# A change to a kernel

A Trainium2 kernel in raw Bass. Each change is traced through the code before it is run; then its result is given, and at the end why.

## The inputs

From the reference program:

~~~python
kernel_name = 'mk_gnn_preln_d4_gnn_r8_1a58f6'
~~~

The reference program's inputs, by name, type and shape:

~~~text
x: float32 [1250, 512]
src: int32 [40000]
dst: int32 [40000]
edge_attr_20: float32 [40000, 20]
edge_attr_4: float32 [40000, 4]
edge_type_32: int32 [40000]
edge_weight: float32 [40000]
edge_weight1: float32 [40000, 1]
L0_gnn_bases: float32 [8, 512, 512]
L0_gnn_w_comp: float32 [32, 8]
L0_gnn_h_bias: float32 [512]
L1_gnn_W1: float32 [512, 512]
L1_gnn_b1: float32 [512]
L1_gnn_W2: float32 [512, 512]
L1_gnn_b2: float32 [512]
L2_gnn_w_in2f_s: float32 [128, 32]
L2_gnn_w_in2f_v: float32 [128, 32]
L2_gnn_W1: float32 [20, 32]
L2_gnn_b1: float32 [32]
L2_gnn_W2: float32 [32, 192]
L2_gnn_b2: float32 [192]
L2_gnn_w_f2o1_s: float32 [64, 128]
L2_gnn_w_f2o1_v: float32 [64, 128]
L2_gnn_w_f2o2_s: float32 [128, 128]
L2_gnn_w_f2o2_v: float32 [128, 128]
L3_gnn_label: int32 [1]
L3_gnn_W1_l: float32 [512, 512]
L3_gnn_W1_r: float32 [512, 512]
L3_gnn_b1: float32 [512]
L3_gnn_W2_l: float32 [512, 512]
L3_gnn_W2_r: float32 [512, 512]
L3_gnn_b2: float32 [512]
~~~

## The kernel

This version passes the check below. Parts that the changes do not touch are left out, as marked.

~~~python
import concourse.bass as bass
from concourse import mybir
from contextlib import ExitStack
P = 128
NODES, FEAT, EDGES = 1250, 512, 40000
BLOCKS = -(-NODES // P)
LAST = NODES - (BLOCKS - 1) * P
HALF = BLOCKS // 2
KIN = FEAT // P
CHUNKS = 320
REAL_CHUNKS = -(-EDGES // P)
TAIL = EDGES - (REAL_CHUNKS - 1) * P
BASES, RELS = 8, 32
WIN = 16
WINDOWS = -(-NODES // WIN)
DSTP = WINDOWS * WIN
AWIN = WIN * BLOCKS
FULL_QUADS = REAL_CHUNKS // 4
REST = REAL_CHUNKS - 4 * FULL_QUADS
RING = 8
QUAD = 4
LAPS = REAL_CHUNKS // (4 * RING)
STEPS = 81
PLACES = STEPS * QUAD
RADIALS = -(-STEPS // QUAD)
SLOTS = RADIALS * QUAD * QUAD * P
ROW = 32
ZROW = 128
FILLS = 6
YCOL, RCUT, DSTC, SRCC = 20, 24, 25, 26
RAD, HID = 20, 32
MSG = 256
PADDST = 4096
LOG2 = 0.6931471805599453
IS3 = 3.0 ** -0.5
EPS = 1e-5
NEAR = 31
RING_H = 4
UPPER_FIRST = [9, 5, 6, 7, 8, 0, 1, 2, 3, 4]
ETS = 8
SLICES = CHUNKS // QUAD // ETS
assert EDGES // P + BLOCKS <= PLACES
def rows(n):
    return P if n < BLOCKS - 1 else LAST
class Count:
    def __init__(self):
        self.n = 0
    def up(self):
        self.n = self.n + 1
        return 1
def graph_layers(nc, src, dst, dst_next, etype, norm, attr, x, bases, w_comp, h_bias, g_w1, g_b1, g_w2, g_b2,
# ... lines 52 to 56 left out
    ALU, ACT = mybir.AluOpType, mybir.ActivationFunctionType
    h_rows = nc.dram_tensor("h_rows", (NODES, FEAT), f32).ap()
    x1_rows = nc.dram_tensor("x1_rows", (HALF * P, FEAT), f32).ap()
    slots = nc.dram_tensor("slots", (SLOTS, ROW), f32).ap()
    u_rows = nc.dram_tensor("u_rows", (NODES, P), f32).ap()
    ctx = ExitStack()
    with ctx:
        def sb(scope, name, shape, dt):
            return scope.enter_context(nc.sbuf_tensor(name, shape, dt))
        def sem(name):
            return ctx.enter_context(nc.semaphore(name))
        ident = sb(ctx, "ident", [P, P], f32)
        ones = sb(ctx, "ones", [P, P], f32)
# ... lines 70 to 76 left out
        win_i = sb(ctx, "win_i", [1, CHUNKS], i32)
# ... lines 78 to 86 left out
        deg = sb(ctx, "deg", [P, BLOCKS], f32)
        dis = sb(ctx, "dis", [P, BLOCKS], f32)
        inv = sb(ctx, "inv", [P, BLOCKS], f32)
# ... lines 90 to 128 left out
        base_t = sb(part, "base_t", [P, KIN, FEAT], f32)
        xt = sb(part, "xt", [P, 2, FEAT], f32)
# ... lines 131 to 136 left out
        sort_t = cnt[:, :, :].rearrange("p s d -> p (s d)").bitcast(f32)
        run_sum, place, blk_f, slot_f, blk_i, in_blk = (sort_t[:, CHUNKS * i:CHUNKS * (i + 1)] for i in range(6))
        blk_i, in_blk = blk_i.bitcast(i32), in_blk[:, 0:CHUNKS // 2].bitcast(bf16)
        x_low = [xt[:, 0, :], xt[:, 1, :]] + [z[:, 2, m, 0:FEAT] for m in range(2, 5)]
        bias0 = z[:, 2, 5, 0:FEAT]
        deg_part = [z[:, 3, 0, 0:HALF * P], z[:, 3, 1, 0:NODES - HALF * P]]
        x_high = [z[:, 0, j, 0:FEAT] for j in range(5)]
# ... lines 144 to 162 left out
        wb = sb(late, "wb", [P, KIN, FEAT], f32)
        b_a = sb(late, "b_a", [P, FEAT], f32)
        b_b = sb(late, "b_b", [P, FEAT], f32)
# ... lines 166 to 172 left out
        py = sb(late, "py", [P, 2, QUAD, 2 * HID], f32)
# ... lines 174 to 192 left out
        w1_t = [xt[:, 0, :], xt[:, 1, :], z[:, 3, 4, 0:FEAT], z[:, 3, 5, 0:FEAT]]
        ps_all = ctx.enter_context(nc.psum_tensor("ps", [P, 8, 512], f32))
        ps = [ps_all[:, i, :] for i in range(8)]
        acc = ps_all[:, 3:8, :].rearrange("p i n -> p (i n)")
        def semaphores(names):
            return [sem(n) for n in names.split()]
        ld_tab, ld_wc, ld_bias, st_h, st_zero, ld_w12, st_u, ld_mp, ld_mq, ld_x1 = semaphores(
            "ld_tab ld_wc ld_bias st_h st_zero ld_w12 st_u ld_mp ld_mq ld_x1")
        ld_x = semaphores("ld_xp0 ld_xp1 ld_xp2 ld_xp3 ld_xp4")
        ld_et, ld_norm, row_ok, sel_ok, et_ok, et_pe, wc_ok = semaphores(
            "ld_et ld_norm row_ok sel_ok et_ok et_pe wc_ok")
        ld_base = semaphores("ld_base0 ld_base1 ld_base2 ld_base3")
        ld_xl, ld_xz, ld_xh, st_x = semaphores("ld_xl ld_xz ld_xh st_x")
        ld_att, st_att = semaphores("ld_att0 ld_att1"), semaphores("st_att0 st_att1")
        ld_at = semaphores("ld_at0 ld_at1")
        st_o = semaphores("st_o0 st_o1")
        gathered = [sem(f"gathered{i}") for i in range(RING)]
        u_in = [sem(f"u_in{i}") for i in range(QUAD)]
        const, zero_ok, cnt_in, hit_ok, g_o, ga_o, z_zero, z_zero_a, et_hot, win_out, win_pe, cnt_pe, coef_pe, coef_ok, fit_ok = semaphores(
            "const zero_ok cnt_in hit_ok g_o ga_o z_zero z_zero_a et_hot win_out win_pe cnt_pe coef_pe coef_ok fit_ok")
        ln_stat, ln_std, ln_rs, ln_h = semaphores("ln_stat ln_std ln_rs ln_h")
        idx_ok, spread_ok, z_pe, z_add = semaphores("idx_ok spread_ok z_pe z_add")
        g_idx, g_gath, g_spread, g_pe, g_add, edges_done = semaphores(
            "g_idx g_gath g_spread g_pe g_add edges_done")
        in_ok, rank_pe, rank_ok, cnt_zero = semaphores("in_ok rank_pe rank_ok cnt_zero")
        hot_ok, a_pe, a_add, ga_hot, ga_pe, ga_add, cnt_done = semaphores(
            "hot_ok a_pe a_add ga_hot ga_pe ga_add cnt_done")
        tile_pe, half_pe, o_free, o_done, att_ok = semaphores(
            "tile_pe half_pe o_free o_done att_ok")
        adj_act, adj_ok, deg_pe, deg_ok, deg_sq, dis_ok, bias_ok = semaphores(
            "adj_act adj_ok deg_pe deg_ok deg_sq dis_ok bias_ok")
        h_row, tr_pe, ht_ok, lin_pe, hi_ok, agg_pe, pr_pe, out_ok = semaphores(
            "h_row tr_pe ht_ok lin_pe hi_ok agg_pe pr_pe out_ok")
        u_pe, u_ev, t_pe, t_act, h_pe, h_act, h_ok, w_pe, y_ok, p_ok, v_ok, m_ok, m_pe, agg_ok, pre_ok = semaphores(
            "u_pe u_ev t_pe t_act h_pe h_act h_ok w_pe y_ok p_ok v_ok m_ok m_pe agg_ok pre_ok")
        q_t, q_ev, q_o, q_act, q_ok, q_pe, q_x = semaphores("q_t q_ev q_o q_act q_ok q_pe q_x")
        dve_o, act_o = semaphores("dve_o act_o")
        ld_w1, ld_mu, ld_w3, ld_w4, ld_w5, ld_next, split_ok = semaphores("ld_w1 ld_mu ld_w3 ld_w4 ld_w5 ld_next split_ok")
        COUNTS = (HALF + 3, HALF + 1)
        TURN = (5, 4)
        LOW_COUNTS = (BASES * KIN - BLOCKS) * COUNTS[0]
        assert LOW_COUNTS % QUAD == 0 and CHUNKS - LOW_COUNTS <= BASES * KIN * COUNTS[1]
        REAL_QUADS = -(-REAL_CHUNKS // QUAD)
        ATT_DONE = [16 * len([t for t in range(REAL_CHUNKS) if t // QUAD % 2 == par]) for par in range(2)]
        def steps(eng, n, first, last, body, skip=0):
            for i in range(skip, first):
                body(i)
            with eng.Fori(first, n - last) as i:
                body(i)
            for i in range(n - last, n):
                body(i)
        def valid(st):
            return not isinstance(st, int) or 0 <= st < STEPS
        def message_steps(eng, body):
            for st in range(-QUAD, 8):
                body(st, st // QUAD, st % 2, st % 8)
            with eng.Fori(1, STEPS // 8) as i:
                for s8 in range(8):
                    body(i * 8 + s8, i * 2 + s8 // QUAD, s8 % 2, s8)
            for st in range(STEPS // 8 * 8, STEPS):
                body(st, st // QUAD, st % 2, st % 8)
        def more(r):
            return not isinstance(r, int) or r < RADIALS
        def loaded(r, rpar):
            return (r - rpar) * 8 + 16
        def lap16(st, s):
            return 2 * (st - s) + 16 * (s // 8) + 16
        def in_reg(eng, value):
            return value if isinstance(value, int) else eng.to_reg(value)
        def after(eng, s, value):
            if not isinstance(value, int) or value > 0:
                eng.wait_ge(s, value)
# ... lines 265 to 290 left out
            def attributes(g, par, lap):
                after(sp, st_att[par], 16 * QUAD * lap)
                sp.dma_start(att[:, par, :, :], attr[:, bass.ds(g * QUAD, QUAD), :]).then_inc(ld_att[par], 16)
            def attribute_pair(i):
                for par in range(2):
                    attributes(2 * i + par, par, i)
# ... lines 297 to 308 left out
            def sorted_quad(qn, par):
                if not isinstance(qn, int) or qn >= 2:
                    sp.wait_ge(u_in[QUAD - 1], 64 * (qn - 1))
                    sp.wait_ge(t_pe, qn - 1)
                    sp.wait_ge(y_ok, qn - 1)
                sp.dma_start(at[:, par, :, :, :].rearrange("p s c w -> p (s c w)"),
                             slots[bass.ds(qn * QUAD * QUAD * P, QUAD * QUAD * P), :].rearrange(
                                 "(p t) w -> p (t w)", p=P)).then_inc(ld_at[par], 16)
# ... lines 317 to 329 left out
            def sorted_pair(i):
                for par in range(2):
                    sorted_quad(2 * i + par, par)
# ... lines 333 to 344 left out
        def _(act):
            def normed_rows(k, i, n, src_t, to):
                r = rows(n)
                act.wait_ge(ln_rs, BLOCKS * k + i + 1)
                return nc.scalar.activation(to, src_t[0:r, n, :], ACT.Relu, bias=nmr[0:r, n:n + 1], scale=rstd[0:r, n:n + 1])
            def std_of(k, i, n):
                r = rows(n)
                act.wait_ge(ln_stat, BLOCKS * k + i + 1)
                nc.scalar.activation(std[0:r, n:n + 1], mv[0:r, n, 1:2], ACT.Sqrt, bias=epsb[0:r, :]).then_inc(ln_std, 1)
            def row_slot(q, n):
                after(act, tr_pe, q - RING_H + 1)
                return hr[0:rows(n), q % RING_H, :]
            def evacuate_transposed(q, n):
                r = rows(n)
                act.wait_ge(tr_pe, q + 1)
                nc.scalar.activation(ht[:, :, n * P:n * P + r],
                                     ps[TURN[q % 2]][:, :].rearrange("p (k c) -> p k c", k=KIN)[:, :, 0:r], ACT.Copy)\
                    .then_inc(ht_ok, 1)
            def upper_part(p, n, scale=1.0):
                r = rows(n)
                act.wait_ge(lin_pe, p + 1)
                nc.scalar.activation(hs[0:r, n, :], ps[6 + p % 2][0:r, :], ACT.Copy, scale=scale).then_inc(hi_ok, 1)
            act.wait_ge(const, 1)
            def clear(to, n):
                nc.scalar.activation(to, epsb[:, :].to_broadcast([P, n]), ACT.Copy, scale=0.0).then_inc(z_zero_a, 1)
            clear(zk[3][:, BLOCKS * FEAT:BASES * DSTP], BASES * DSTP - BLOCKS * FEAT)
            clear(zk[2][:, 0:BASES * DSTP // 2], BASES * DSTP // 2)
# ... lines 372 to 377 left out
            act.wait_ge(st_h, 16 * BLOCKS)
            clear(x_in.rearrange("p n f -> p (n f)"), BLOCKS * FEAT)
            act.wait_ge(edges_done, 1)
            for m in range(2):
                act.dma_start(x_low[m], x[m * P:(m + 1) * P, :]).then_inc(ld_xl, 16)
            def base_tile(use, k):
                if use:
                    act.wait_ge(tile_pe, (use - 1) * KIN + k + 1)
                act.dma_start(base_t[:, k, :], bases[use % BASES, k * P:(k + 1) * P, :]).then_inc(ld_base[k], 16)
            for use in range(BASES + 1):
                for k in range(KIN):
                    base_tile(use, k)
            act.wait_ge(half_pe, 1)
            for m in range(2, HALF):
                act.dma_start(x_low[m], x[m * P:(m + 1) * P, :]).then_inc(ld_xz, 16)
            act.dma_start(bias0, h_bias.to_broadcast([P, FEAT])).then_inc(ld_bias, 16)
            for m in range(HALF, BLOCKS):
                act.dma_start(x_high[m - HALF][0:rows(m), :], x[m * P:m * P + rows(m), :]).then_inc(ld_xh, 16)
            for m in range(HALF):
                act.wait_ge(o_done, m + 1)
                act.dma_start(x1_rows[m * P:(m + 1) * P, :], x_low[m]).then_inc(st_x, 16)
            for use in range(BASES + 1, 2 * BASES):
                for k in range(KIN):
                    base_tile(use, k)
                if use == BASES + 2:
                    act.wait_ge(st_x, 16 * HALF)
                    for k in range(KIN):
                        act.dma_start(w1_t[k], g_w1[k * P:(k + 1) * P, :]).then_inc(ld_w1, 16)
            act.wait_ge(deg_ok, 1)
            nc.scalar.activation(dis[:, :], deg[:, :], ACT.Sqrt, bias=1.0).then_inc(deg_sq, 1)
            act.wait_ge(half_pe, 2)
            act.dma_start(xs[:, 0:HALF, :], x1_rows.rearrange("(n p) f -> p n f", p=P)).then_inc(ld_x1, 16)
            act.dma_start(wb[:, :, :], g_w2.rearrange("(k p) f -> p k f", p=P)).then_inc(ld_w12, 16)
            for t, w in ((b_a, g_b1), (b_b, g_b2)):
                act.dma_start(t[:, :], w.to_broadcast([P, FEAT])).then_inc(ld_w12, 16)
            for i in range(BLOCKS + 4):
                if i < BLOCKS:
                    std_of(1, i, UPPER_FIRST[i])
# ... lines 416 to 420 left out
                if 5 <= i < BLOCKS:
                    act.wait_ge(o_done, BLOCKS)
                    nc.scalar.activation(adj[:, i, :], cnt[:, i, 0:NODES], ACT.Copy).then_inc(adj_act, 1)
                if i >= 4:
                    n = UPPER_FIRST[i - 4]
                    act.wait_ge(dis_ok, 1)
                    upper_part(i - 4, n, dis[0:rows(n), n:n + 1])
            act.wait_ge(adj_ok, BLOCKS)
            act.dma_start(ws_t[:, :], m_ws).then_inc(ld_mu, 16)
            act.dma_start(wv_t[:, :], m_wv).then_inc(ld_mu, 16)
            for n in range(BLOCKS + 1):
# ... lines 432 to 649 left out
        def _(pe):
# ... lines 651 to 656 left out
            def spread_types(i):
                j, half = i // 2, i % 2
                mm(ps[3 + half][:, :], et_sel[:, j, :, :].rearrange("p q r -> p (q r)"), et_b[:, half * 4 * P:(half + 1) * 4 * P],
                   start=True, stop=True).then_inc(et_pe, 1)
# ... lines 661 to 680 left out
            def add_edges(bank, h_slot, s_of):
                for k in range(KIN):
                    last = mm(bank[:, k * P:(k + 1) * P], gath[:, h_slot, k * P:(k + 1) * P],
                              s_of.rearrange("p b d -> p (b d)"), start=True, stop=True)
                return last
            def edge_ring(i, first, chunks=RING):
                for slot in range(chunks):
                    if slot % QUAD == 0:
                        pe.wait_ge(spread_ok, i * 2 + slot // QUAD + 1)
                    pe.wait_ge(gathered[slot], i * 16 + 16)
                    if not first:
                        pe.wait_ge(z_add, i * RING + slot - RING + 2)
                    add_edges(ps[slot], slot, spread[:, slot // QUAD, slot % QUAD, :, :]).then_inc(z_pe, 1)
# ... lines 694 to 705 left out
                def transpose_rows(q, n, vectors=False):
                    r = rows(n)
                    pe.wait_ge(h_row, q + 1)
                    after(pe, ht_ok, q - 1)
                    bank, h = ps[TURN[q % 2]], hr[0:r, q % RING_H, :]
                    for k in range(KIN):
                        part = h[:, k - 1 + P:FEAT:3] if vectors and k else h[:, k * P:(k + 1) * P]
                        last = nc.tensor.transpose(bank[:, k * P:k * P + r], part, ident[0:r, 0:r])
                    last.then_inc(tr_pe, 1)
                def product(p, q, n, w):
                    r = rows(n)
                    pe.wait_ge(ht_ok, q + 1)
                    after(pe, split_ok, p - 1)
                    for k in range(KIN):
                        last = mm(ps[6 + p % 2][0:r, :], ht[:, k, n * P:n * P + r], w[k], start=(k == 0), stop=(k == KIN - 1))
                    last.then_inc(lin_pe, 1)
# ... lines 722 to 732 left out
                def weight(t):
                    return [t[:, k, :] for k in range(KIN)]
# ... lines 735 to 782 left out
                def load_places(ap):
                    return nc.values_load_multi_w_load_instructions(
                        ap, engines=[mybir.EngineType.PE], min_val=0, max_val=MSG * (BLOCKS - 1),
                        skip_runtime_bounds_check_because="counted on the chip")[1]
# ... lines 787 to 880 left out
            def rank(k):
                pe.wait_ge(in_ok, k + 1)
                mm(ps[5][:, 0:CHUNKS], below[:, :], in_blk, start=True, stop=True)
                mm(ps[6][:, 0:CHUNKS], ones_b[:, :], in_blk, start=True, stop=True).then_inc(rank_pe, 1)
            def count(t):
                pe.wait_ge(hot_ok, t + 1)
                if t >= 2:
                    pe.wait_ge(a_add, t)
                mm(ps[5 + t % 2][:, 0:AWIN], hot_s[:, t % QUAD, :], hot_d[:, t % QUAD, :], start=True, stop=True)\
                    .then_inc(a_pe, 1)
            def degrees():
                pe.wait_ge(cnt_done, 1)
                for n in range(BLOCKS):
                    r = rows(n)
                    part_of, a = deg_part[n // HALF], n % HALF * P
                    last = mm(ps[7][0:r, n:n + 1], part_of[:, a:a + r], ones[:, 0:1], start=True, stop=True)
                last.then_inc(deg_pe, 1)
            def base_products(between):
                pe.wait_ge(edges_done, 1)
                for half in range(2):
                    for b in range(BASES):
                        for k in range(KIN):
                            use = half * BASES + b
                            pe.wait_ge(ld_base[k], 16 * (use + 1))
                            for j in range(HALF):
                                n = half * HALF + j
                                if half and b == 0 and k == 0:
                                    pe.wait_ge(o_free, j + 1)
                                if use == 2 * BASES - 1 and k == KIN - 1 and j == 0:
                                    degrees()
                                last = mm(ps[j][0:rows(n), :], z[:, k, b, n * P:n * P + rows(n)], base_t[:, k, :],
                                          start=(b == 0 and k == 0), stop=(b == BASES - 1 and k == KIN - 1))
                                if j == HALF - 1:
                                    last.then_inc(tile_pe, 1)
                                between((use * KIN + k) * HALF + j)
                    mm(ps[5 if half else 7][0:1, 2 * BLOCKS:2 * BLOCKS + 1], ones[:, 0:1], ones[:, 0:1], start=True, stop=True)\
                        .then_inc(half_pe, 1)
            def rank_and_count(i):
                tile, j = i // HALF, i % HALF
                if tile < BLOCKS:
                    if j == HALF - 1:
                        rank(tile)
                    return
                half = tile // (BASES * KIN)
                t = LOW_COUNTS + (tile - BASES * KIN) * COUNTS[1] if half else (tile - BLOCKS) * COUNTS[0]
                for c in range(t + j * COUNTS[half] // HALF, t + (j + 1) * COUNTS[half] // HALF):
                    if c < REAL_CHUNKS:
                        count(c)
            with pe.If(fit == 1):
                base_products(rank_and_count)
                layers(hs, hl, adj)
            with pe.Else():
                for k in range(BLOCKS):
                    rank(k)
                with pe.Fori(0, REAL_CHUNKS) as c:
                    with pe.Fori(0, WINDOWS) as k:
                        pe.wait_ge(ga_hot, c * WINDOWS + k + 1)
                        mm(ps[5][:, 0:AWIN], hot_s[:, 0, :], hot_d[:, 0, :], start=True, stop=True).then_inc(ga_pe, 1)
                base_products(lambda i: None)
                layers(hs[:, :, :].bitcast(f32), hl[:, :, :].bitcast(f32), adj_any)
        @block.vector
        def _(dve):
            v = nc.vector
            n_v = Count()
            def layernorm(k, src_t, ready, between=None, order=range(BLOCKS)):
                at_stat, at_std = {}, {}
                def stats(i):
                    if i < BLOCKS:
                        n = order[i]
                        ready(n)
                        v.bn_stats(stat6[0:rows(n), n, :], src_t[0:rows(n), n, :]).then_inc(dve_o, n_v.up())
                        at_stat[i] = n_v.n
                    if 1 <= i < BLOCKS + 1:
                        n, r = order[i - 1], rows(order[i - 1])
                        dve.wait_ge(dve_o, at_stat[i - 1])
                        v.bn_aggr(mv[0:r, n, :], stat6[0:r, n, :]).then_inc(ln_stat, 1)
                for i in range(BLOCKS + 3):
                    stats(i)
                    if between:
                        between(i)
                    if 2 <= i < BLOCKS + 2:
                        n, r = order[i - 2], rows(order[i - 2])
                        dve.wait_ge(ln_std, BLOCKS * k + i - 1)
                        v.reciprocal(rstd[0:r, n:n + 1], std[0:r, n:n + 1]).then_inc(dve_o, n_v.up())
                        at_std[i - 2] = n_v.n
                    if 3 <= i < BLOCKS + 3:
                        n, r = order[i - 3], rows(order[i - 3])
                        dve.wait_ge(dve_o, at_std[i - 3])
                        v.scalar_tensor_tensor(nmr[0:r, n:n + 1], mv[0:r, n, 0:1], -1.0, rstd[0:r, n:n + 1],
                                               ALU.mult, ALU.mult).then_inc(ln_rs, 1)
# ... lines 971 to 1041 left out
            def beside(i):
                if i == 2:
                    split_weights()
                if i >= 3:
                    coefficients(i - 3)
# ... lines 1047 to 1049 left out
            def load4(ap, most):
                return nc.values_load_multi_w_load_instructions(
                    ap, engines=[mybir.EngineType.DVE], min_val=0, max_val=most,
                    skip_runtime_bounds_check_because="clamped or counted on the chip")[1]
            def make_hit(g, par):
                v.tensor_tensor(hit[:, par, :, :], iota_w[:, :].unsqueeze(1).broadcast_to([P, QUAD, WIN]),
                                offs[:, bass.ds(g * QUAD, QUAD)].unsqueeze(2).broadcast_to([P, QUAD, WIN]),
                                ALU.is_equal).then_inc(hit_ok, 1)
            def make_spread(g, par):
                dve.wait_ge(hit_ok, g + 1)
                v.tensor_tensor(spread[:, par, :, :, :],
                                hit[:, par, :, :].unsqueeze(2).broadcast_to([P, QUAD, BASES, WIN]),
                                coef[:, bass.ds(g * QUAD, QUAD), :].unsqueeze(3).broadcast_to([P, QUAD, BASES, WIN]),
                                ALU.mult).then_inc(spread_ok, 1)
            def add_chunk(t, bank, w):
                dve.wait_ge(z_pe, t + 1)
                dve.wait_ge(z_add, t + 1)
                zw = z[:, :, :, bass.ds(w, WIN)]
                v.tensor_tensor(zw, zw, bank[:, :].rearrange("p (k b d) -> p k b d", k=KIN, b=BASES), ALU.add)\
                    .then_inc(z_add, 1)
            def add_quad(g, par, further, chunks=QUAD):
                w = load4(win_i[0:1, bass.ds(g * QUAD, QUAD)], DSTP - WIN)
                for q in range(chunks):
                    if q == 3 and further:
                        dve.wait_ge(z_pe, g * QUAD + QUAD)
                        make_spread(g + 2, par)
                    add_chunk(g * QUAD + q, ps[par * QUAD + q], w[q])
                    if q == 0 and further:
                        make_hit(g + 2, par)
# ... lines 1079 to 1123 left out
            for k in range(BLOCKS):
# ... lines 1125 to 1130 left out
                v.tensor_scalar(sized_i[:, 0:1], run_sum[:, CHUNKS - 1:CHUNKS], P - 1.0, None, ALU.add)\
                    .then_inc(dve_o, n_v.up())
                v.tensor_tensor(place, run_sum, ps[6][:, 0:CHUNKS], ALU.subtract).then_inc(dve_o, n_v.up())
                dve.wait_ge(dve_o, n_v.n - 1)
                v.tensor_scalar(sized_i[:, 1:2], sized_i[:, 0:1], 7, 7, ALU.logical_shift_right, ALU.logical_shift_left)\
                    .then_inc(dve_o, n_v.up())
                dve.wait_ge(dve_o, n_v.n - 1)
                v.tensor_tensor(place, place, ps[5][:, 0:CHUNKS], ALU.add).then_inc(dve_o, n_v.up())
                dve.wait_ge(dve_o, n_v.n - 1)
                v.tensor_copy(start_k[:, k + 1:k + 2], sized_i[:, 1:2]).then_inc(dve_o, n_v.up())
# ... lines 1141 to 1154 left out
            v.tensor_tensor(slot_i[:, :], low_bits, blk_i, ALU.bitwise_or).then_inc(rank_ok, 1)
            def make_hot(t, slot):
                v.tensor_scalar(hot_s[:, slot, :], iota_a[:, 0:P], srclo[:, bass.ds(t, 1)], None, ALU.is_equal)
                v.tensor_scalar(hot_d[:, slot, :], iota_a[:, :], acol[:, bass.ds(t, 1)], None, ALU.is_equal)\
                    .then_inc(hot_ok, 1)
            def count_quad(g, further=QUAD, chunks=QUAD):
                w = load4(win_i[0:1, bass.ds(g * QUAD, QUAD)], DSTP - WIN)
                for q in range(chunks):
                    t = g * QUAD + q
                    dve.wait_ge(a_pe, t + 1)
                    dve.wait_ge(a_add, t + 1)
                    cw = cnt[:, :, bass.ds(w[q], WIN)]
                    v.tensor_tensor(cw, cw, ps[5 + q % 2][:, 0:AWIN].rearrange("p (d s) -> p s d", s=BLOCKS), ALU.add)\
                        .then_inc(a_add, 1)
                    if q < further:
                        make_hot(t + QUAD, q)
            def take_low():
                dve.wait_ge(half_pe, 1)
                for m in range(HALF):
                    dve.wait_ge(ld_xl if m < 2 else ld_xz, 32 if m < 2 else 48)
                    v.tensor_tensor(x_low[m], ps[m], x_low[m], ALU.add).then_inc(o_free, 1)
                dve.wait_ge(ld_bias, 16)
                for m in range(HALF):
                    dve.wait_ge(o_free, m + 1)
                    v.tensor_tensor(x_low[m], x_low[m], bias0, ALU.add).then_inc(o_done, 1)
            def sum_blocks():
                for i, (a, b) in enumerate(((0, HALF * P), (HALF * P, NODES))):
                    last = v.tensor_reduce(deg_part[i], cnt[:, :, a:b].rearrange("p s d -> p d s"),
                                           mybir.AxisListType.X, ALU.add)
                last.then_inc(cnt_done, 1)
            shared_waits = n_v.n
            def layers(graph, near):
                n_v.n = shared_waits
                def lower_part(p, n, scale=None):
                    r = rows(n)
                    bank, up = ps[6 + p % 2][0:r, :], hs[0:r, n, :].bitcast(f32)
                    dve.wait_ge(hi_ok, p + 1)
                    if scale is None:
                        v.tensor_tensor(hl[0:r, n, :], bank, up, ALU.subtract).then_inc(split_ok, 1)
                    else:
                        v.scalar_tensor_tensor(hl[0:r, n, :], bank, scale, up, ALU.mult, ALU.subtract).then_inc(split_ok, 1)
                def scaled(n):
                    return dis[0:rows(n), n:n + 1]
                v.memset(deg[:, :], 0.0).then_inc(dve_o, n_v.up())
                dve.wait_ge(dve_o, n_v.n)
                dve.wait_ge(ld_xh, 16 * HALF)
                dve.wait_ge(ld_bias, 16)
                for m in range(HALF, BLOCKS):
                    r = rows(m)
                    v.tensor_tensor(x_high[m - HALF][0:r, :], x_high[m - HALF][0:r, :], bias0[0:r, :], ALU.add)\
                        .then_inc(bias_ok, 1)
                dve.wait_ge(deg_pe, 1)
                v.tensor_copy(deg[:, 0:BLOCKS - 1], ps[7][:, 0:BLOCKS - 1])
                v.tensor_copy(deg[0:LAST, BLOCKS - 1:BLOCKS], ps[7][0:LAST, BLOCKS - 1:BLOCKS]).then_inc(deg_ok, 1)
                dve.wait_ge(deg_ok, 1)
                v.tensor_scalar(inv[:, :], deg[:, :], 1.0, None, ALU.max).then_inc(dve_o, n_v.up())
                dve.wait_ge(dve_o, n_v.n)
                v.reciprocal(inv[:, :], inv[:, :])
                dve.wait_ge(deg_sq, 1)
                v.reciprocal(dis[:, :], dis[:, :]).then_inc(dis_ok, 1)
                dve.wait_ge(dis_ok, 1)
                dve.wait_ge(bias_ok, HALF)
                dve.wait_ge(half_pe, 2)
                def taken(n):
                    r = rows(n)
                    if n >= HALF:
                        v.tensor_tensor(xs[0:r, n, :], ps[n - HALF][0:r, :], x_high[n - HALF][0:r, :], ALU.add)\
                            .then_inc(o_done, 1)
                        dve.wait_ge(o_done, HALF + UPPER_FIRST.index(n) + 1)
                    else:
                        dve.wait_ge(ld_x1, 16)
                def early_lower(i):
                    if i >= 8:
                        lower_part(i - 8, UPPER_FIRST[i - 8], scaled(UPPER_FIRST[i - 8]))
                layernorm(1, xs, taken, between=early_lower, order=UPPER_FIRST)
                for s in range(HALF):
# ... lines 1231 to 1233 left out
                    diag = graph[0:P, s, s * P:(s + 1) * P]
                    v.tensor_tensor(diag, diag.bitcast(f32), ident[:, :], ALU.add).then_inc(adj_ok, 1)
                for s in range(HALF, BLOCKS):
                    r = rows(s)
                    dve.wait_ge(adj_act, s - HALF + 1)
                    if not near:
                        v.tensor_copy(graph[:, s, :], cnt[:, s, 0:NODES]).then_inc(dve_o, n_v.up())
                        dve.wait_ge(dve_o, n_v.n)
                    diag = graph[0:r, s, s * P:s * P + r]
                    v.tensor_tensor(diag, diag.bitcast(f32), ident[0:r, 0:r], ALU.add).then_inc(adj_ok, 1)
                def add_bias(read):
                    dve.wait_ge(h_row, read)
                    for n in range(BLOCKS):
                        r = rows(n)
                        last = v.tensor_tensor(xs[0:r, n, :], xs[0:r, n, :], b_b[0:r, :], ALU.add)
                    last.then_inc(dve_o, n_v.up())
                    dve.wait_ge(dve_o, n_v.n)
                dve.wait_ge(ld_w12, 48)
                add_bias(BLOCKS)
                for n in range(BLOCKS):
# ... lines 1254 to 1272 left out
                def second(n):
                    r = rows(n)
                    dve.wait_ge(agg_pe, BLOCKS + n + 1)
                    v.scalar_tensor_tensor(xs[0:r, n, :], ps[(BLOCKS + n) % 4][0:r, :], scaled(n), xs[0:r, n, :],
                                           ALU.mult, ALU.add).then_inc(out_ok, 1)
                    dve.wait_ge(out_ok, BLOCKS + n + 1)
# ... lines 1279 to 1311 left out
                def slot_words(rpar, a, b):
                    return at[:, rpar, :, :, :].rearrange("p s c w -> p (s c) w")[:, :, a:b]
# ... lines 1314 to 1415 left out
            with dve.If(fit == 1):
                v.memset(turn[:, 1:2], 0.0).then_inc(a_add, 1)
                for t in range(QUAD):
                    make_hot(t, t)
                with dve.Fori(0, LOW_COUNTS // QUAD) as g:
                    count_quad(g)
                take_low()
                with dve.Fori(LOW_COUNTS // QUAD, FULL_QUADS - 1) as g:
                    count_quad(g)
                count_quad(FULL_QUADS - 1, REST)
                count_quad(FULL_QUADS, 0, REST)
                dve.wait_ge(a_add, REAL_CHUNKS + 1)
                sum_blocks()
                layers(adj, True)
            with dve.Else():
                v.memset(turn[:, 1:2], 0.0).then_inc(ga_add, 1)
                with dve.Fori(0, REAL_CHUNKS) as c:
# ... lines 1433 to 1438 left out
                    with dve.Fori(0, WINDOWS) as k:
# ... lines 1440 to 1446 left out
                        v.tensor_tensor(cw, cw, ps[5][:, 0:AWIN].rearrange("p (d s) -> p s d", s=BLOCKS), ALU.add)\
                            .then_inc(ga_add, 1)
                dve.wait_ge(ga_add, REAL_CHUNKS * WINDOWS + 1)
                take_low()
                sum_blocks()
                layers(adj_any, False)
def kernel(x, src, dst, edge_attr_20, edge_attr_4, edge_type_32, edge_weight, edge_weight1, L0_gnn_bases, L0_gnn_w_comp,
           L0_gnn_h_bias, L1_gnn_W1, L1_gnn_b1, L1_gnn_W2, L1_gnn_b2, L2_gnn_w_in2f_s, L2_gnn_w_in2f_v, L2_gnn_W1,
           L2_gnn_b1, L2_gnn_W2, L2_gnn_b2, L2_gnn_w_f2o1_s, L2_gnn_w_f2o1_v, L2_gnn_w_f2o2_s, L2_gnn_w_f2o2_v,
           L3_gnn_label, L3_gnn_W1_l, L3_gnn_W1_r, L3_gnn_b1, L3_gnn_W2_l, L3_gnn_W2_r, L3_gnn_b2):
    import numpy as np
    import concourse.bacc as bacc
    from concourse.bass_utils import run_bass_kernel_spmd
    def by_chunks(a, fill=0):
        a = np.asarray(a).reshape(EDGES, -1)
        pad = np.full((CHUNKS * P - EDGES, a.shape[1]), fill, a.dtype)
        return np.concatenate([a, pad]).reshape(CHUNKS, P, -1).transpose(1, 0, 2)
    order = [0, 3, 1, 2]
    f32 = np.float32
    etype = by_chunks(edge_type_32)[:, :, 0].reshape(P, SLICES, ETS, QUAD).transpose(1, 3, 2, 0).reshape(SLICES * QUAD, ETS * P)
    words = [np.asarray(edge_attr_20), np.asarray(edge_attr_4), np.asarray(edge_weight).reshape(EDGES, 1),
             np.asarray(dst, np.int32).reshape(EDGES, 1).view(f32), np.asarray(src, np.int32).reshape(EDGES, 1).view(f32),
             np.zeros((EDGES, ROW - SRCC - 1), f32)]
    arrays = dict(
        src=by_chunks(src)[:, :, 0], dst=by_chunks(dst, PADDST)[:, :, 0], etype=etype,
        dst_next=by_chunks(np.append(np.asarray(dst)[1:], np.asarray(dst)[-1:]), PADDST)[:, :, 0],
        norm=by_chunks(edge_weight1)[:, :, 0], attr=by_chunks(np.concatenate(words, axis=1)), x=x,
        bases=L0_gnn_bases, w_comp=L0_gnn_w_comp, h_bias=np.asarray(L0_gnn_h_bias).reshape(1, FEAT),
        g_w1=L1_gnn_W1, g_b1=np.asarray(L1_gnn_b1).reshape(1, FEAT), g_w2=L1_gnn_W2,
        g_b2=np.asarray(L1_gnn_b2).reshape(1, FEAT),
        m_ws=L2_gnn_w_in2f_s, m_wv=L2_gnn_w_in2f_v, m_w1=L2_gnn_W1, m_b1=np.asarray(L2_gnn_b1).reshape(HID, 1),
        m_w2=np.asarray(L2_gnn_W2).reshape(HID, HID, 6)[:, :, order].transpose(0, 2, 1).reshape(HID, 4 * HID),
        m_b2=np.asarray(L2_gnn_b2).reshape(HID, 6)[:, order].T.reshape(1, 4 * HID),
        m_os=L2_gnn_w_f2o1_s, m_ov=L2_gnn_w_f2o1_v, m_qs=L2_gnn_w_f2o2_s, m_qv=L2_gnn_w_f2o2_v,
        s_w1l=np.asarray(L3_gnn_W1_l).T, s_w1r=np.asarray(L3_gnn_W1_r).T, s_b1=np.asarray(L3_gnn_b1).reshape(1, FEAT),
        s_w2l=np.asarray(L3_gnn_W2_l).T, s_w2r=np.asarray(L3_gnn_W2_r).T, s_b2=np.asarray(L3_gnn_b2).reshape(1, FEAT))
    nc = bacc.Bacc("TRN2", target_bir_lowering=False, num_devices=1)
    ins, args = {}, {}
    for name, a in arrays.items():
        a = np.ascontiguousarray(a)
        ins[f"in_{name}_dram"] = a
        args[name] = nc.dram_tensor(f"in_{name}_dram", a.shape, mybir.dt.from_np(a.dtype), kind="ExternalInput").ap()
    args["out"] = nc.dram_tensor("out_0_dram", (NODES, FEAT), mybir.dt.float32, kind="ExternalOutput").ap()
    graph_layers(nc, **args)
    r = run_bass_kernel_spmd(nc, [ins], core_ids=[0])
    return r.results[0]["out_0_dram"]
~~~

## The check

Each version is built for the chip and then run in the instruction-level simulator with its race detector on. The run must end, and the outputs must be finite and agree with the reference within bounds. A version can fail by a data race, a semaphore race, a deadlock, NaN or inf, wrong values, a read of memory that it has not written, or a refusal by the build. The simulator fills memory that was never written with NaN and refuses most reads of bytes that still belong to an earlier tile.

## Change 1, to the kernel above

~~~diff
--- before.py
+++ after.py
@@ -137,7 +137,8 @@
         sort_t = cnt[:, :, :].rearrange("p s d -> p (s d)").bitcast(f32)
         run_sum, place, blk_f, slot_f, blk_i, in_blk = (sort_t[:, CHUNKS * i:CHUNKS * (i + 1)] for i in range(6))
         blk_i, in_blk = blk_i.bitcast(i32), in_blk[:, 0:CHUNKS // 2].bitcast(bf16)
-        x_low = [xt[:, 0, :], xt[:, 1, :]] + [z[:, 2, m, 0:FEAT] for m in range(2, 5)]
+        x_low = [z[:, 2, m, 0:FEAT] for m in range(HALF)]
+        x_add = [z[:, 1, m, 0:FEAT] for m in range(HALF)]
         bias0 = z[:, 2, 5, 0:FEAT]
         deg_part = [z[:, 3, 0, 0:HALF * P], z[:, 3, 1, 0:NODES - HALF * P]]
         x_high = [z[:, 0, j, 0:FEAT] for j in range(5)]
@@ -219,8 +220,8 @@
             "hot_ok a_pe a_add ga_hot ga_pe ga_add cnt_done")
         tile_pe, half_pe, o_free, o_done, att_ok = semaphores(
             "tile_pe half_pe o_free o_done att_ok")
-        adj_act, adj_ok, deg_pe, deg_ok, deg_sq, dis_ok, bias_ok = semaphores(
-            "adj_act adj_ok deg_pe deg_ok deg_sq dis_ok bias_ok")
+        adj_act, adj_ok, deg_pe, deg_ok, deg_sq, dis_ok, bias_ok, low_ok = semaphores(
+            "adj_act adj_ok deg_pe deg_ok deg_sq dis_ok bias_ok low_ok")
         h_row, tr_pe, ht_ok, lin_pe, hi_ok, agg_pe, pr_pe, out_ok = semaphores(
             "h_row tr_pe ht_ok lin_pe hi_ok agg_pe pr_pe out_ok")
         u_pe, u_ev, t_pe, t_act, h_pe, h_act, h_ok, w_pe, y_ok, p_ok, v_ok, m_ok, m_pe, agg_ok, pre_ok = semaphores(
@@ -228,10 +229,14 @@
         q_t, q_ev, q_o, q_act, q_ok, q_pe, q_x = semaphores("q_t q_ev q_o q_act q_ok q_pe q_x")
         dve_o, act_o = semaphores("dve_o act_o")
         ld_w1, ld_mu, ld_w3, ld_w4, ld_w5, ld_next, split_ok = semaphores("ld_w1 ld_mu ld_w3 ld_w4 ld_w5 ld_next split_ok")
-        COUNTS = (HALF + 3, HALF + 1)
+        COUNTS, FIRST_COUNT = HALF + 2, BLOCKS + 3
         TURN = (5, 4)
-        LOW_COUNTS = (BASES * KIN - BLOCKS) * COUNTS[0]
-        assert LOW_COUNTS % QUAD == 0 and CHUNKS - LOW_COUNTS <= BASES * KIN * COUNTS[1]
+        OCT = 2 * QUAD
+        OCTS = REAL_CHUNKS // OCT
+        LOW_OCT, LOW_STEP = (BASES * KIN - FIRST_COUNT) * COUNTS // OCT + 4, 3
+        LAST_ORDER = [HALF - 1, 0, 1, 2, 3]
+        assert REAL_CHUNKS == OCTS * OCT + 1 and LOW_OCT + HALF * LOW_STEP < OCTS
+        assert FIRST_COUNT + -(-REAL_CHUNKS // COUNTS) <= (2 * BASES - 1) * KIN
         REAL_QUADS = -(-REAL_CHUNKS // QUAD)
         ATT_DONE = [16 * len([t for t in range(REAL_CHUNKS) if t // QUAD % 2 == par]) for par in range(2)]
         def steps(eng, n, first, last, body, skip=0):
@@ -378,8 +383,6 @@
             act.wait_ge(st_h, 16 * BLOCKS)
             clear(x_in.rearrange("p n f -> p (n f)"), BLOCKS * FEAT)
             act.wait_ge(edges_done, 1)
-            for m in range(2):
-                act.dma_start(x_low[m], x[m * P:(m + 1) * P, :]).then_inc(ld_xl, 16)
             def base_tile(use, k):
                 if use:
                     act.wait_ge(tile_pe, (use - 1) * KIN + k + 1)
@@ -387,29 +390,39 @@
             for use in range(BASES + 1):
                 for k in range(KIN):
                     base_tile(use, k)
-            act.wait_ge(half_pe, 1)
-            for m in range(2, HALF):
-                act.dma_start(x_low[m], x[m * P:(m + 1) * P, :]).then_inc(ld_xz, 16)
+                if use == 1:
+                    for k in range(2):
+                        act.dma_start(w1_t[k], g_w1[k * P:(k + 1) * P, :]).then_inc(ld_w1, 16)
+            for m in range(HALF):
+                if m < HALF - 1:
+                    act.wait_ge(half_pe, m + 1)
+                else:
+                    act.wait_ge(tile_pe, BASES * KIN)
+                nc.scalar.activation(x_low[m], ps[m], ACT.Copy).then_inc(o_free, 1)
             act.dma_start(bias0, h_bias.to_broadcast([P, FEAT])).then_inc(ld_bias, 16)
-            for m in range(HALF, BLOCKS):
-                act.dma_start(x_high[m - HALF][0:rows(m), :], x[m * P:m * P + rows(m), :]).then_inc(ld_xh, 16)
+            for k in range(KIN):
+                base_tile(BASES + 1, k)
+                act.dma_start(x_add[k], x[k * P:(k + 1) * P, :]).then_inc(ld_xl, 16)
+            act.dma_start(x_add[HALF - 1], x[(HALF - 1) * P:HALF * P, :]).then_inc(ld_xl, 16)
+            for k in range(KIN):
+                base_tile(BASES + 2, k)
+                m = HALF + k
+                act.dma_start(x_high[m - HALF], x[m * P:m * P + P, :]).then_inc(ld_xh, 16)
+            m = BLOCKS - 1
+            act.dma_start(x_high[m - HALF][0:LAST, :], x[m * P:m * P + LAST, :]).then_inc(ld_xh, 16)
+            for k in range(KIN):
+                base_tile(BASES + 3, k)
+            for k in range(2, KIN):
+                act.dma_start(w1_t[k], g_w1[k * P:(k + 1) * P, :]).then_inc(ld_w1, 16)
+            for use in range(BASES + 4, 2 * BASES):
+                for k in range(KIN):
+                    base_tile(use, k)
             for m in range(HALF):
                 act.wait_ge(o_done, m + 1)
                 act.dma_start(x1_rows[m * P:(m + 1) * P, :], x_low[m]).then_inc(st_x, 16)
-            for use in range(BASES + 1, 2 * BASES):
-                for k in range(KIN):
-                    base_tile(use, k)
-                if use == BASES + 2:
-                    act.wait_ge(st_x, 16 * HALF)
-                    for k in range(KIN):
-                        act.dma_start(w1_t[k], g_w1[k * P:(k + 1) * P, :]).then_inc(ld_w1, 16)
-            act.wait_ge(deg_ok, 1)
-            nc.scalar.activation(dis[:, :], deg[:, :], ACT.Sqrt, bias=1.0).then_inc(deg_sq, 1)
-            act.wait_ge(half_pe, 2)
+            act.wait_ge(st_x, 16 * HALF)
+            act.wait_ge(tile_pe, (2 * BASES - 1) * KIN)
             act.dma_start(xs[:, 0:HALF, :], x1_rows.rearrange("(n p) f -> p n f", p=P)).then_inc(ld_x1, 16)
-            act.dma_start(wb[:, :, :], g_w2.rearrange("(k p) f -> p k f", p=P)).then_inc(ld_w12, 16)
-            for t, w in ((b_a, g_b1), (b_b, g_b2)):
-                act.dma_start(t[:, :], w.to_broadcast([P, FEAT])).then_inc(ld_w12, 16)
             for i in range(BLOCKS + 4):
                 if i < BLOCKS:
                     std_of(1, i, UPPER_FIRST[i])
@@ -423,8 +436,15 @@
                     nc.scalar.activation(adj[:, i, :], cnt[:, i, 0:NODES], ACT.Copy).then_inc(adj_act, 1)
                 if i >= 4:
                     n = UPPER_FIRST[i - 4]
-                    act.wait_ge(dis_ok, 1)
+                    if i == 4:
+                        act.wait_ge(deg_ok, 1)
+                        nc.scalar.activation(dis[:, :], deg[:, :], ACT.Sqrt, bias=1.0).then_inc(deg_sq, 1)
+                        act.wait_ge(dis_ok, 1)
                     upper_part(i - 4, n, dis[0:rows(n), n:n + 1])
+                    if i == 4:
+                        act.dma_start(wb[:, :, :], g_w2.rearrange("(k p) f -> p k f", p=P)).then_inc(ld_w12, 16)
+                        for t, w in ((b_a, g_b1), (b_b, g_b2)):
+                            act.dma_start(t[:, :], w.to_broadcast([P, FEAT])).then_inc(ld_w12, 16)
             act.wait_ge(adj_ok, BLOCKS)
             act.dma_start(ws_t[:, :], m_ws).then_inc(ld_mu, 16)
             act.dma_start(wv_t[:, :], m_wv).then_inc(ld_mu, 16)
@@ -897,35 +917,42 @@
                 last.then_inc(deg_pe, 1)
             def base_products(between):
                 pe.wait_ge(edges_done, 1)
-                for half in range(2):
-                    for b in range(BASES):
-                        for k in range(KIN):
-                            use = half * BASES + b
-                            pe.wait_ge(ld_base[k], 16 * (use + 1))
-                            for j in range(HALF):
-                                n = half * HALF + j
-                                if half and b == 0 and k == 0:
-                                    pe.wait_ge(o_free, j + 1)
-                                if use == 2 * BASES - 1 and k == KIN - 1 and j == 0:
-                                    degrees()
-                                last = mm(ps[j][0:rows(n), :], z[:, k, b, n * P:n * P + rows(n)], base_t[:, k, :],
-                                          start=(b == 0 and k == 0), stop=(b == BASES - 1 and k == KIN - 1))
-                                if j == HALF - 1:
-                                    last.then_inc(tile_pe, 1)
-                                between((use * KIN + k) * HALF + j)
-                    mm(ps[5 if half else 7][0:1, 2 * BLOCKS:2 * BLOCKS + 1], ones[:, 0:1], ones[:, 0:1], start=True, stop=True)\
-                        .then_inc(half_pe, 1)
+                def product_of(half, b, k, j):
+                    n = half * HALF + j
+                    return mm(ps[j][0:rows(n), :], z[:, k, b, n * P:n * P + rows(n)], base_t[:, k, :],
+                              start=(b == 0 and k == 0), stop=(b == BASES - 1 and k == KIN - 1))
+                for use in range(2 * BASES - 1):
+                    half, b = use // BASES, use % BASES
+                    for k in range(KIN):
+                        pe.wait_ge(ld_base[k], 16 * (use + 1))
+                        for j in range(HALF):
+                            if half and b == 0 and k == 0:
+                                pe.wait_ge(o_free, j + 1)
+                            last = product_of(half, b, k, j)
+                            if j == HALF - 1:
+                                last.then_inc(tile_pe, 1)
+                            elif use == BASES - 1 and k == KIN - 1:
+                                last.then_inc(half_pe, 1)
+                            between((use * KIN + k) * HALF + j)
+                for k in range(KIN):
+                    pe.wait_ge(ld_base[k], 16 * 2 * BASES)
+                for j in LAST_ORDER:
+                    if j == LAST_ORDER[-1]:
+                        degrees()
+                    for k in range(KIN):
+                        last = product_of(1, BASES - 1, k, j)
+                    last.then_inc(half_pe, 1)
             def rank_and_count(i):
                 tile, j = i // HALF, i % HALF
                 if tile < BLOCKS:
                     if j == HALF - 1:
                         rank(tile)
                     return
-                half = tile // (BASES * KIN)
-                t = LOW_COUNTS + (tile - BASES * KIN) * COUNTS[1] if half else (tile - BLOCKS) * COUNTS[0]
-                for c in range(t + j * COUNTS[half] // HALF, t + (j + 1) * COUNTS[half] // HALF):
-                    if c < REAL_CHUNKS:
-                        count(c)
+                t = (tile - FIRST_COUNT) * COUNTS
+                if tile >= FIRST_COUNT:
+                    for c in range(t + j * COUNTS // HALF, t + (j + 1) * COUNTS // HALF):
+                        if c < REAL_CHUNKS:
+                            count(c)
             with pe.If(fit == 1):
                 base_products(rank_and_count)
                 layers(hs, hl, adj)
@@ -1157,26 +1184,27 @@
                 v.tensor_scalar(hot_s[:, slot, :], iota_a[:, 0:P], srclo[:, bass.ds(t, 1)], None, ALU.is_equal)
                 v.tensor_scalar(hot_d[:, slot, :], iota_a[:, :], acol[:, bass.ds(t, 1)], None, ALU.is_equal)\
                     .then_inc(hot_ok, 1)
-            def count_quad(g, further=QUAD, chunks=QUAD):
-                w = load4(win_i[0:1, bass.ds(g * QUAD, QUAD)], DSTP - WIN)
+            def count_oct(g, further=OCT, chunks=OCT):
+                w = load4(win_i[0:1, bass.ds(g * OCT, OCT)], DSTP - WIN)
                 for q in range(chunks):
-                    t = g * QUAD + q
+                    t = g * OCT + q
                     dve.wait_ge(a_pe, t + 1)
                     dve.wait_ge(a_add, t + 1)
                     cw = cnt[:, :, bass.ds(w[q], WIN)]
                     v.tensor_tensor(cw, cw, ps[5 + q % 2][:, 0:AWIN].rearrange("p (d s) -> p s d", s=BLOCKS), ALU.add)\
                         .then_inc(a_add, 1)
                     if q < further:
-                        make_hot(t + QUAD, q)
-            def take_low():
-                dve.wait_ge(half_pe, 1)
-                for m in range(HALF):
-                    dve.wait_ge(ld_xl if m < 2 else ld_xz, 32 if m < 2 else 48)
-                    v.tensor_tensor(x_low[m], ps[m], x_low[m], ALU.add).then_inc(o_free, 1)
+                        make_hot(t + QUAD, q % QUAD)
+            def take_low(m):
+                r = rows(HALF + m)
+                dve.wait_ge(o_free, HALF)
+                dve.wait_ge(ld_xl, 16 * HALF)
+                dve.wait_ge(ld_xh, 16 * HALF)
                 dve.wait_ge(ld_bias, 16)
-                for m in range(HALF):
-                    dve.wait_ge(o_free, m + 1)
-                    v.tensor_tensor(x_low[m], x_low[m], bias0, ALU.add).then_inc(o_done, 1)
+                v.tensor_tensor(x_low[m], x_low[m], x_add[m], ALU.add).then_inc(low_ok, 1)
+                v.tensor_tensor(x_high[m][0:r, :], x_high[m][0:r, :], bias0[0:r, :], ALU.add).then_inc(bias_ok, 1)
+                dve.wait_ge(low_ok, m + 1)
+                v.tensor_tensor(x_low[m], x_low[m], bias0, ALU.add).then_inc(o_done, 1)
             def sum_blocks():
                 for i, (a, b) in enumerate(((0, HALF * P), (HALF * P, NODES))):
                     last = v.tensor_reduce(deg_part[i], cnt[:, :, a:b].rearrange("p s d -> p d s"),
@@ -1197,33 +1225,31 @@
                     return dis[0:rows(n), n:n + 1]
                 v.memset(deg[:, :], 0.0).then_inc(dve_o, n_v.up())
                 dve.wait_ge(dve_o, n_v.n)
-                dve.wait_ge(ld_xh, 16 * HALF)
-                dve.wait_ge(ld_bias, 16)
-                for m in range(HALF, BLOCKS):
-                    r = rows(m)
-                    v.tensor_tensor(x_high[m - HALF][0:r, :], x_high[m - HALF][0:r, :], bias0[0:r, :], ALU.add)\
-                        .then_inc(bias_ok, 1)
-                dve.wait_ge(deg_pe, 1)
-                v.tensor_copy(deg[:, 0:BLOCKS - 1], ps[7][:, 0:BLOCKS - 1])
-                v.tensor_copy(deg[0:LAST, BLOCKS - 1:BLOCKS], ps[7][0:LAST, BLOCKS - 1:BLOCKS]).then_inc(deg_ok, 1)
-                dve.wait_ge(deg_ok, 1)
-                v.tensor_scalar(inv[:, :], deg[:, :], 1.0, None, ALU.max).then_inc(dve_o, n_v.up())
-                dve.wait_ge(dve_o, n_v.n)
-                v.reciprocal(inv[:, :], inv[:, :])
-                dve.wait_ge(deg_sq, 1)
-                v.reciprocal(dis[:, :], dis[:, :]).then_inc(dis_ok, 1)
-                dve.wait_ge(dis_ok, 1)
                 dve.wait_ge(bias_ok, HALF)
-                dve.wait_ge(half_pe, 2)
+                def degrees():
+                    dve.wait_ge(deg_pe, 1)
+                    v.tensor_copy(deg[:, 0:BLOCKS - 1], ps[7][:, 0:BLOCKS - 1])
+                    v.tensor_copy(deg[0:LAST, BLOCKS - 1:BLOCKS], ps[7][0:LAST, BLOCKS - 1:BLOCKS]).then_inc(deg_ok, 1)
+                    dve.wait_ge(deg_ok, 1)
+                    v.tensor_scalar(inv[:, :], deg[:, :], 1.0, None, ALU.max).then_inc(dve_o, n_v.up())
+                    dve.wait_ge(dve_o, n_v.n)
+                    v.reciprocal(inv[:, :], inv[:, :])
                 def taken(n):
                     r = rows(n)
                     if n >= HALF:
+                        dve.wait_ge(half_pe, HALF + UPPER_FIRST.index(n))
                         v.tensor_tensor(xs[0:r, n, :], ps[n - HALF][0:r, :], x_high[n - HALF][0:r, :], ALU.add)\
                             .then_inc(o_done, 1)
                         dve.wait_ge(o_done, HALF + UPPER_FIRST.index(n) + 1)
                     else:
                         dve.wait_ge(ld_x1, 16)
                 def early_lower(i):
+                    if i == 3:
+                        degrees()
+                    if i == 6:
+                        dve.wait_ge(deg_sq, 1)
+                        v.reciprocal(dis[:, :], dis[:, :]).then_inc(dis_ok, 1)
+                        dve.wait_ge(dis_ok, 1)
                     if i >= 8:
                         lower_part(i - 8, UPPER_FIRST[i - 8], scaled(UPPER_FIRST[i - 8]))
                 layernorm(1, xs, taken, between=early_lower, order=UPPER_FIRST)
@@ -1417,13 +1443,15 @@
                 v.memset(turn[:, 1:2], 0.0).then_inc(a_add, 1)
                 for t in range(QUAD):
                     make_hot(t, t)
-                with dve.Fori(0, LOW_COUNTS // QUAD) as g:
-                    count_quad(g)
-                take_low()
-                with dve.Fori(LOW_COUNTS // QUAD, FULL_QUADS - 1) as g:
-                    count_quad(g)
-                count_quad(FULL_QUADS - 1, REST)
-                count_quad(FULL_QUADS, 0, REST)
+                with dve.Fori(0, LOW_OCT) as g:
+                    count_oct(g)
+                for m in range(HALF):
+                    take_low(m)
+                    a = LOW_OCT + m * LOW_STEP
+                    with dve.Fori(a, a + LOW_STEP if m < HALF - 1 else OCTS - 1) as g:
+                        count_oct(g)
+                count_oct(OCTS - 1, QUAD + 1)
+                count_oct(OCTS, 0, 1)
                 dve.wait_ge(a_add, REAL_CHUNKS + 1)
                 sum_blocks()
                 layers(adj, True)
@@ -1447,7 +1475,8 @@
                         v.tensor_tensor(cw, cw, ps[5][:, 0:AWIN].rearrange("p (d s) -> p s d", s=BLOCKS), ALU.add)\
                             .then_inc(ga_add, 1)
                 dve.wait_ge(ga_add, REAL_CHUNKS * WINDOWS + 1)
-                take_low()
+                for m in range(HALF):
+                    take_low(m)
                 sum_blocks()
                 layers(adj_any, False)
 def kernel(x, src, dst, edge_attr_20, edge_attr_4, edge_type_32, edge_weight, edge_weight1, L0_gnn_bases, L0_gnn_w_comp,
~~~

### Trace

1. Hunks in order.
 - Views: `x_low` moves wholly to `z[:, 2, m, 0:FEAT]`; new `x_add` at `z[:, 1, m, 0:FEAT]`.
 - Semaphores: new `low_ok`.
 - Constants: `COUNTS`, `FIRST_COUNT`, `OCT`, `OCTS`, `LOW_OCT`, `LOW_STEP`, `LAST_ORDER`, with asserts.
 - ACT: the lower results leave banks `ps[0..4]` by activation with `o_free`; loads of `x_add`, `x_high`, `w1_t`, `bias0` are placed among the `base_tile` calls; `xs` load waits on `tile_pe`; `wb`, `b_a`, `b_b` and the `Sqrt` move into the layernorm loop.
 - PE: `base_products` reordered for its last use; `half_pe` now counts 9; the dummy matmuls go; `rank_and_count` uses 7 counts per tile.
 - DVE: `count_oct`, `take_low(m)` with the bias of `x_high`, `degrees` and the reciprocal inside `early_lower`, `taken` waits on `half_pe`; the fit branch puts `take_low(m)` between count loops, and the other branch calls it five times.

2. Constants. `REAL_CHUNKS` = 313, `OCTS` = 39, and 39·8 + 1 = 313. `COUNTS` = 7, `FIRST_COUNT` = 13. `LOW_OCT` = (32 − 13)·7 // 8 + 4 = 133 // 8 + 4 = 20. 20 + 15 = 35 < 39. 13 + 45 = 58 ≤ 60. Both asserts hold.

3. Do the new views hit live parts of `z`? Lower products read columns 0:640 and upper ones 640:1250. `x_low`, `x_add`, `x_high`, `bias0` end at column 512. `x_low` is written after `half_pe` ≥ 1, when the last lower product of bank 0 is done; its k = 2, b = 0..4 regions were read at earlier uses, and the Trainium skill states that matmuls complete in program order. `x_add` waits for `tile_pe` ≥ 33. `w1_t[2]` and `w1_t[3]` at `z[:, 3, 4..5]` come after `base_tile(11, 3)`, which waits for 44. These regions are free in time.

4. Evacuation. The activations of m = 0..3 wait for `half_pe` m + 1, and m = 4 waits for `tile_pe` ≥ 32. PE waits `o_free` j + 1 before it rewrites bank j. ACT on bank 1 beside PE on bank 0 is a pair of different banks. Closed by `pe.wait_ge(o_free, j + 1)`.

5. `half_pe`. First half: j = 0..3 at use 7, k = 3 give 4. `LAST_ORDER` = [4, 0, 1, 2, 3] gives 5..9. `taken(n)` waits 5 + index, with `UPPER_FIRST` starting 9, 5, 6, 7, 8, that is banks 4, 0, 1, 2, 3. The order matches.

6. Hot slots. Four prior `make_hot` calls, then oct g makes t + 4 in slot q % 4, the slot of t, after `a_pe` t + 1. Octs 0..37 give 304 more; `count_oct(38, QUAD + 1)` makes chunks 308..312. The total is 313. `count_oct(39, 0, 1)` reads `win_i` 312:320, which ends at `CHUNKS`. In range.

7. Can DVE, ACT and PE all pass the first `take_low`? In the fit branch DVE runs `dve.Fori(0, LOW_OCT)`: 160 chunks, 0..159. After it `a_add` = 1 (memset) + 160 = 161, and `hot_ok` = 4 + 160 = 164. Then `take_low(0)` waits `o_free` ≥ 5, `ld_xl` ≥ 80, `ld_xh` ≥ 80, `ld_bias` ≥ 16. No count follows until all four are met.

8. ACT's side. The `x_add` loads follow `base_tile(9, k)`, whose wait is `tile_pe` ≥ 8·4 + k + 1 = 33..36. The `x_high` loads follow `base_tile(BASES + 2, k)`, use 10, with `tile_pe` ≥ 9·4 + k + 1 = 37, 38, 39, 40. The fifth, for `BLOCKS - 1`, comes after all four. So `ld_xh` = 80 needs 40 finished tiles.

9. PE's side. `between` runs after each product, and `tile_pe` rises only with j = 4. Tile 13 starts at t = 0 and tile 31 counts 126..132, so the lower half ends without needing more than DVE gives. Tile 35 starts at (35 − 13)·7 = 154 and counts 154..160; count 160 needs `hot_ok` ≥ 161 and `a_add` ≥ 160, both met. So `tile_pe` reaches 36. Tile 36 starts at 161: j = 0 gives range(161, 162), and count 161 needs `hot_ok` ≥ 162 and `a_add` ≥ 161, met exactly. j = 1 gives range(162, 163): count 162 has `hot_ok` ≥ 163 met by 164, but `pe.wait_ge(a_add, t)` asks 162 against 161.

10. Is there another source for 162? `a_add` rises only by the memset and by the add in `count_oct`, which DVE reaches next after `take_low(0)`. PE therefore stops inside tile 36 before its j = 4 product, and `tile_pe` stays 36. ACT stops in `base_tile(10, 0)` at 37, before any `x_high` DMA, so `ld_xh` stays 0. DVE waits for `ld_xh` ≥ 80. The three wait in a ring: DVE on ACT's DMAs, ACT on `tile_pe`, PE on `a_add`.

11. Could a small slip in step 9 undo this? Forty tiles require counts through tile 39, which starts at 26·7 = 182 and ends at 188. DVE has served 160, so the gap is 28 chunks. The old code had no such ring: `dve.wait_ge(ld_xh, 16 * HALF)` stood in `layers`, after every count, and its mid-count `take_low` needed loads that hung on `half_pe` 1.

12. Does the fit branch run? The setting of `fit` is left out. With 40000 edges over 1250 nodes, 32 per node on average, a chunk of 128 edges covers about four nodes if the edges are sorted by `dst`, well within a window of 16, and the short-count branch is the one built for it. The other branch makes all counts before `base_products`, so `take_low` there meets no such ring.

13. Remaining places. `xs` lower rows are loaded at `tile_pe` ≥ 60, and upper rows are written from `half_pe` ≥ 5, while the last products still read `base_t` and upper `z`; where `xs` lies is left out, so an overlap cannot be judged. `wb` waits behind `upper_part(0)`, hence behind `lin_pe` ≥ 1 and all base products. `early_lower(3)` runs `degrees` after `taken` of index 3, and before that PE needs only `cnt_done`, already given. `Sqrt` at i = 4 and `dis_ok` at DVE's i = 6 follow each other: `ln_std` for these trips is issued by ACT before its `dis_ok` wait.

14. Weighing. The ring of step 10 is independent of timing, since every count in it is fixed by program order, and it comes before the layers where any `xs` overlap would matter. Register use of eight window loads per oct is not stated by the Trainium skill and shows no printed limit. The forecast is that the run stops with DVE in `take_low(0)`, ACT in `base_tile(10, 0)` and PE in count 162.

Verdict before the run: it deadlocks (chance of passing: 4 in 100).

### Result

The version deadlocked.

~~~text
DeadlockException: Deadlock detected!
simulate(): machine quiescent with 11 timeline(s) still parked — deadlock:
  Core 0: DVE waits for ACT, ACT waits for PE, PE waits for DVE.
  The program has branches, so an instruction said to be still to come may never run.
  Core 0: DVE is stuck at I-10803 (EventSemaphore, just before kernel.py:1204): ld_xh (Sem128) is 0 and must be >= 80. ACT I-389 (DMACopy, kernel.py:410) would add 16, but comes 1 instruction after I-388, where ACT is stuck; 4 more instructions would add to it.
  Core 0: ACT is stuck at I-388 (DMACopy, kernel.py:389): tile_pe (Sem190) is 36 and must be >= 37. PE I-3650 (Matmult, kernel.py:922) would add 1, but comes 9 instructions after I-3638, where PE is stuck; 83 more instructions would add to it.
  Core 0: PE is stuck at I-3638 (Matmult, kernel.py:909): a_add (Sem185) is 161 and must be >= 162. DVE I-10840 (TensorTensor, kernel.py:1194) would add 1, but comes 11 instructions after I-10803, where DVE is stuck; 48 more instructions would add to it.
  Core 0: SP is stuck at I-141 (EventSemaphore, just before kernel.py:310): adj_ok (Sem196) is 0 and must be >= 10. DVE I-11927 (TensorTensor, kernel.py:1261) would add 1, but comes 450 instructions after I-10803, where DVE is stuck; 21 more instructions would add to it.
  Core 0: PL is stuck at I-2131 (EventSemaphore, just before kernel.py:644): adj_ok (Sem196) is 0 and must be >= 10. DVE I-11927 (TensorTensor, kernel.py:1261) would add 1, but comes 450 instructions after I-10803, where DVE is stuck; 21 m
~~~

## Trying a fix

Steps 7 to 10 found this ring: DVE holds `ld_xh` 0 against 80, ACT `tile_pe` 36 against 37, PE `a_add` 161 against 162. `LOW_OCT` = 20 sets it off; a repair must serve the counts through tile 39 before `take_low(0)`.

~~~diff
--- before.py
+++ after.py
@@ -234,5 +234,5 @@
         OCT = 2 * QUAD
         OCTS = REAL_CHUNKS // OCT
-        LOW_OCT, LOW_STEP = (BASES * KIN - FIRST_COUNT) * COUNTS // OCT + 4, 3
+        LOW_OCT, LOW_STEP = (BASES * KIN - FIRST_COUNT) * COUNTS // OCT + 8, 2
         LAST_ORDER = [HALF - 1, 0, 1, 2, 3]
         assert REAL_CHUNKS == OCTS * OCT + 1 and LOW_OCT + HALF * LOW_STEP < OCTS
~~~

`LOW_OCT` becomes 24, so `a_add` reaches 193 and `hot_ok` 196 before `take_low(0)`. Count 188, the last of tile 39, needs 188 and 189, so `tile_pe` reaches 40 and all `x_high` loads start. `LOW_STEP` = 2 keeps the assert: 34 < 39. The count loops still cover octs 0 to 37. The risk is a later fault that the ring hid, such as an overlap of `xs` or the order around `deg_sq` and `dis_ok`. Chance of passing: 77 in 100.

The patched version deadlocked.

~~~text
DeadlockException: Deadlock detected!
simulate(): machine quiescent with 9 timeline(s) still parked — deadlock:
  Core 0: DVE waits for ACT, ACT waits for DVE.
  The program has branches, so an instruction said to be still to come may never run.
  Core 0: DVE is stuck at I-11871 (Reciprocal, kernel.py:1251): deg_sq (Sem199) is 0 and must be >= 1. ACT I-480 (Activation, kernel.py:441) would add 1, but comes 2 instructions after I-476, where ACT is stuck.
  Core 0: ACT is stuck at I-476 (Activation, kernel.py:354): ln_rs (Sem167) is 13 and must be >= 14. DVE I-11876 (TensorScalarPtr, kernel.py:996) would add 1, but comes 3 instructions after I-11871, where DVE is stuck; 56 more instructions would add to it.
[cut]
~~~

### A second try, on top of the first

The first ring is gone and a second one, hidden behind it, shows. DVE stands in `early_lower(6)` at `deg_sq` 0 against 1. ACT waits for `ln_rs` 14 in `normed_rows`, 2 instructions before the `Sqrt` of its trip i = 4. `ln_rs` 14 is index 3, and `layernorm` issues that product at i = 6, but after `between(6)`. Each side thus waits for what the other does next; the change's line `if i == 6:` set it off. The reciprocal must come after the `ln_rs` of i = 6 and before `lower_part` at i = 8, which reads `dis`; `between(7)` is that place. Of DVE's own wait at i = 7, `ln_std` 16 comes from ACT's trip 5, after `dis_ok`, so it must not move past `between`. The message is cut after ACT's line.

~~~diff
--- before.py
+++ after.py
@@ -1247,5 +1247,5 @@
                     if i == 3:
                         degrees()
-                    if i == 6:
+                    if i == 7:
                         dve.wait_ge(deg_sq, 1)
                         v.reciprocal(dis[:, :], dis[:, :]).then_inc(dis_ok, 1)
~~~

At i = 6 DVE needs `ln_std` 15, which ACT's trips 0 to 4 issue first, so `ln_rs` reaches 14 and ACT goes on to the `Sqrt`. At i = 7 `deg_sq` arrives, `dis_ok` lets `upper_part(0)` run, and trip 5 gives `ln_std` 16. `lower_part(0)` at i = 8 finds `dis` ready. What stays open is the left-out ACT lines 416 to 420 and where `xs` lies, which could bring a race. Chance of passing: 80 in 100.

The patched version passed the check.

The pass confirms both waits: `LOW_OCT` = 24 frees the `ld_xh` ring and `i == 7` the `deg_sq` one. It cures them, though no chip ran it; `take_low(0)` starts 32 chunks later. Not so in the first try is "must serve the counts through tile 39": `tile_pe` rises before the last `between`, so PE need only issue the counts through 186, for which DVE must have served chunks 0 to 184. Nor is serving more counts the only repair: the `ld_xh` wait, with the bias adds that need it, could also go back behind the counts. No assert ties `LOW_OCT` to that need. The open guesses about left-out lines stay unproven, though no fault showed.

## Why change 1 failed

The rule is from the code: a wait may not stand ahead of an instruction, on the same engine, that the awaited increment needs. It was broken twice. For the first fault, `dve.wait_ge(ld_xh, 16 * HALF)` stood in `layers` before the change, behind every count.

For the second, the change moved the reciprocal of `dis` from before `layernorm` into `early_lower(6)`. In trip i = 6 `between` runs ahead of the `scalar_tensor_tensor` that ends index 3. ACT first needs that index and only then issues the `Sqrt`. Before the change the `Sqrt` stood ahead of ACT's layernorm loop and the reciprocal ahead of DVE's, so neither depended on a normalized row. In trip 7 index 3 is already out, and `lower_part` first reads `dis` in trip 8.

A chip would likely hang as well (not run); the Trainium skill's page on debugging hangs names unsatisfiable semaphore waits as a cause.

The trace in hindsight. The verdict was right, and the fault it forecast is the one reported. Steps 7 to 10 decided it.

Step 11 is false in "the gap is 28 chunks" and in needing counts to 188: `tile_pe` rises on the j = 4 product before its `between`, so tile 39 needs counts only through 186, that is `a_add` ≥ 186, which is 25 short.

Step 12 guessed the branch from left-out lines; the blamed `a_add` wait, which only that branch issues, confirms it.

Step 13 passed over a second fault. It let `Sqrt` at i = 4 and `dis_ok` at DVE's i = 6 "follow each other" and checked only `ln_std`; ACT's trip 4 also waits for an `ln_rs` that DVE issues after `between(6)`. The run of the first try showed this, and the patched version moves the reciprocal to `i == 7`. The `xs` overlap of that step rested on left-out lines too; the patched version leaves those waits alone and passed.

To carry over. When a wait is moved ahead of work that feeds the other engines, count how far they can run on what has been served so far, and check that this reaches the increments that the awaited count needs. Do it for each moved wait, since the first deadlock can hide later ones.
